# A change to a kernel

A Trainium2 kernel in raw Bass. Each change is traced through the code before it is run; then its result is given, and at the end why.

## The inputs

From the reference program:

~~~python
kernel_name = 'mk_seq_postln_d1_jaxref_r4_3487b8'
~~~

The reference program's inputs, by name, type and shape:

~~~text
L0_attn_x: float32 [8, 512, 256]
L0_attn_c_attn_w: float32 [768, 256]
L0_attn_c_attn_b: float32 [768]
L0_attn_q2l_w: float32 [32, 16]
L0_attn_q2l_b: float32 [32]
L0_attn_kv2l_w: float32 [32, 16]
L0_attn_kv2l_b: float32 [32]
L0_attn_l2o_w: float32 [16, 32]
L0_attn_l2o_b: float32 [16]
L0_attn_wqk_w: float32 [32, 32]
L0_attn_wqk_b: float32 [32]
L0_attn_cproj_w: float32 [256, 256]
L0_attn_cproj_b: float32 [256]
L0_ffn_norm_g: float32 [256]
L0_ffn_norm_b: float32 [256]
L0_ffn_slot_g: float32 [256]
L0_ffn_slot_b: float32 [256]
L0_ffn_scale: float32 [1]
L0_ffn_slot_embeds: float32 [16, 64, 256]
L0_ffn_Wg: float32 [16, 256, 512]
L0_ffn_bg: float32 [16, 512]
L0_ffn_Wu: float32 [16, 256, 512]
L0_ffn_bu: float32 [16, 512]
L0_ffn_Wd: float32 [16, 512, 256]
L0_ffn_bd: float32 [16, 256]
~~~

## The kernel

This version passes the check below. Parts that the changes do not touch are left out, as marked.

~~~python
import concourse.bass as bass
from concourse import mybir
B, T, C = 8, 512, 256
H, HD, L = 16, 16, 32
E, S, F, DO = 16, 64, 512, 256
P = 128
GH = P // L
G = H // GH
NT = T // P
NC = C // P
NS = E * S // P
NF = F // P
NP = E // 2
TERMS = 3
KS_ROWS = TERMS * L
EPS = 1e-5
SCALE = float(L) ** -0.5
MASKED = -1e30
RSQRT_MAGIC = 1597463007.0
NEWTON = 3
RING = 3
QUAD = 4
GROUP_SLOTS = 8
SPAN = G * GROUP_SLOTS
MAX_UNITS = ((0, 0, 4), (1, 0, 4), (2, 0, 2), (2, 2, 2), (3, 0, 2), (3, 2, 2))
EXP_UNITS = ((0, 0, 2), (0, 2, 2), (1, 0, 2), (1, 2, 2), (2, 0, 4), (3, 0, 4))
EXP_LAST = (1, 3, 4, 5)
STACK = tuple((n, h) for n in range(TERMS) for h in range(GH))
STACK_SHARES = (STACK[0::2], STACK[1::2])
SHARED_STACKS = 1
ROPE_TURNED = (("sin", 0, 0),)
EARLY_FILLERS = 8
FILLERS = {("lat", 0, 0): 4}
PV_WITH = (1, 1, 3, 3)
UNIT_SLOTS = GROUP_SLOTS / len(MAX_UNITS)
PE_AT = {"lat": -20.25, "wqk": -9.25, "max": 0.0, "neg": 11.0, "exp": 13.25, "v": 14.55, "pv": 15.75, "yT": 28.75, "yTT": 53.5, "cproj": 58.5, "wv": -10.384, "seT": 5.624}
ACT_AT = {"stack": -9.0, "xth": -30.5, "lat": -22.0, "khi": -12.85, "qhi": -9.6, "neg": 9.57, "exp": 11.74, "y": 22.25, "yTT": 52.85, "apply": 76.25, "wlat": -30.402, "senorm": -2.024, "seT": 7, "seh": 9.429}
DVE_AT = {"xtl": -32.0, "blat": -28.9, "kvrows": -28.8, "slotg": -28.781, "shuffle": -21.3, "cos": -17.25, "qlo": -10.0, "max": -3.11, "negmax": 6.05, "v": 11.5, "yT": 26.15, "cproj": 55.1, "ln": 56.75, "wlat": -30.314, "wv": -17.071, "sestat": -23.24, "sescale": -7.5, "sel": 9.985}
POOL_AT = {"sin": -26.06, "add": -23.69, "klo": -21.92, "mask": 2.69, "bias": 42.5}
SP_AT = {"xt": -52.5, "x": 28.5, "stack": -22.15, "store": 83.25}
PE_EARLY = {("lat", 0, 1): -11.099, ("lat", 0, 2): -6.473, ("lat", 0, 3): 2.93, ("wqk", 0, 0): -9.817, ("wqk", 0, 1): -5.784, ("wqk", 0, 2): 5.42, ("v", 0): 14.309}
ACT_EARLY = {("lat", 0, 1): -17.39, ("lat", 0, 2): -6.025, ("lat", 0, 3): 2.059, ("khi", 0, 0): -14.377, ("khi", 0, 1): -5.841, ("khi", 0, 2): 5.453, ("qhi", 0, 0): -13.3, ("qhi", 0, 1): -4.402, ("qhi", 0, 2): 4.692, ("xth", 1): 1.5, ("stack", 0, 0): -6.105}
DVE_EARLY = {("shuffle", 0, 0): -18.709, ("shuffle", 0, 1): -12.839, ("shuffle", 0, 2): -6.098, ("cos", 0, 0): -18.483, ("cos", 0, 1): -8.794, ("cos", 0, 2): 0.11, ("qlo", 0, 0): -11.852, ("qlo", 0, 1): -3.193, ("qlo", 0, 2): 3.507, ("xtl", 1): 0.126, ("v", 0): 11.369}
POOL_EARLY = {("sin", 0, 0): -27.356, ("sin", 0, 1): -14.142, ("sin", 0, 2): -12.276, ("add", 0, 0): -20.727, ("add", 0, 1): -14.137, ("add", 0, 2): -5.746, ("klo", 0, 0): -20.699, ("klo", 0, 1): -12.957, ("klo", 0, 2): -2.743}
SP_EARLY = {("stack", 0, 0): -23.836, ("stack", 0, 1): -10.032, ("stack", 0, 2): -1.655}
def order(at, front=(), last=(), join=(), early={}):
    todo = []
    def add(slot, step):
        todo.append((early.get(step, slot + at[step[0]]), len(todo), step))
# ... lines 50 to 76 left out
            if 0 <= b < B:
                left = join[n] if n < len(join) else 0
                while len(attention) > left:
                    steps.append(attention.pop(0))
                steps.append((name, b, *more))
                n += 1
    return steps + attention
def fills(steps):
    free, left = list(range(RING)), [0] * QUAD
    slot_of, turn_of = {}, {}
    last = max(n for n, s in enumerate(steps) if s[0] in MISC_STEPS + ("pv",))
    for n, s in enumerate(steps):
        if n == last:
            free.insert(0, RING)
        if s[0] in PAIR_STEPS:
            r = free.pop(0)
            free.append(r)
            slot_of[s], turn_of[s] = r, left[r]
            left[r] += 1
    return slot_of, turn_of, left
PE_FRONT = (
    ("sumT", -1, 1), ("topT", 0), ("c2", 0, 0), ("zT", 1), ("c2", 0, 1), ("topB", 0), ("sumB", -1, 1), ("slots", -1, 1), ("s1", 1, 0),
    ("c2", 0, 2), ("c2", 0, 3), ("s1", 1, 1), ("sumT", 0, 0), ("s1", 1, 2), ("s1", 1, 3), ("sumB", 0, 0), ("slots", 0, 0),
)
ACT_FRONT = (
    ("c2", 0, 0), ("c2", 0, 1), ("xn", 1), ("e", 0, 0), ("e", 0, 1), ("sumB", -1, 1), ("zh", 1), ("e", 0, 2), ("c2", 0, 2), ("s1", 1, 0),
    ("c2", 0, 3), ("e", 0, 3), ("s1", 1, 1), ("s1", 1, 2), ("s1", 1, 3), ("sumB", 0, 0),
)
DVE_FRONT = (
    ("sumT", -1, 1), ("topT", 0), ("zT", 1), ("sub", 0, 0), ("sub", 0, 1), ("xn", 1), ("sub", 0, 2), ("sub", 0, 3), ("slots", -1, 1),
    ("s1", 1, 0), ("s1", 1, 1), ("sumT", 0, 0), ("s1", 1, 2), ("s1", 1, 3), ("rows", 1), ("slots", 0, 0),
)
POOL_FRONT = (
    ("lo", 0, 0), ("lo", 0, 1), ("sum", 0, 0), ("lo", 0, 2), ("zl", 1), ("lo", 0, 3), ("sum", 0, 1),
)
SP_FRONT = (("c2", 0, 0), ("c2", 0, 1), ("slots", -1, 1), ("z", 2), ("slots", 0, 0), ("c2", 0, 2), ("c2", 0, 3))
PE_LAST = (
    ("topT", 0), ("c2", 0, 0), ("sumT", -1, 1), ("topB", 0), ("sumB", -1, 1), ("slots", -1, 1), ("c2", 0, 1), ("slots", 0, 0),
    ("sumT", 0, 0), ("sumB", 0, 0), ("c2", 0, 2), ("c2", 0, 3), ("slots", 0, 1), ("sumT", 0, 1), ("sumB", 0, 1),
)
ACT_LAST = (
    ("c2", 0, 0), ("e", 0, 0), ("e", 0, 1), ("sumB", -1, 1), ("e", 0, 2), ("c2", 0, 1), ("e", 0, 3), ("weight", 0, 1), ("sumB", 0, 0),
    ("weight", 0, 2), ("c2", 0, 2), ("weight", 0, 3), ("c2", 0, 3), ("sumB", 0, 1), ("weight", 0, 0),
)
DVE_LAST = (
    ("topT", 0), ("sumT", -1, 1), ("sub", 0, 0), ("sub", 0, 1), ("sub", 0, 2), ("sub", 0, 3), ("slots", -1, 1), ("sumT", 0, 0),
    ("slots", 0, 0), ("weight", 0, 1), ("weight", 0, 3), ("sumT", 0, 1), ("slots", 0, 1), ("weight", 0, 0),
)
POOL_LAST = (
    ("lo", 0, 0), ("lo", 0, 1), ("sum", 0, 0), ("lo", 0, 2), ("lo", 0, 3), ("sum", 0, 1),
)
SP_LAST = (("weight", 0, 1), ("weight", 0, 2), ("weight", 0, 3), ("slots", -1, 1), ("slots", 0, 0), ("weight", 0, 0), ("weight", 1, 0),
           ("c2", 0, 0), ("c2", 0, 1), ("c2", 0, 2), ("c2", 0, 3), ("slots", 0, 1))
PE_JOIN = (20, 8, 4, 3, 1)
ACT_JOIN = (11, 7, 4, 2, 1, 1, 1, 1, 1, 1, 1, 1, 1, 1, 1, 1, 1, 1, 1, 1, 1, 1, 1, 1, 1, 1, 1, 1, 1, 1, 1, 1, 1, 1, 1, 1, 1)
DVE_JOIN = (5, 4, 4, 3, 2, 2)
SP_JOIN = (5, 4, 2, 2, 2, 2, 2, 2, 2, 2, 2, 1, 1, 1)
POOL_JOIN = ()
PAIR_STEPS = ("lat", "max", "exp", "v", "yTT", "cproj", "wv", "seT", "zT", "s1", "topT", "topB", "sumT", "sumB", "c2", "slots")
MISC_STEPS = ("wqk", "neg", "yT")
def block_kernel(nc, a, out):
    f32, f32r, bf16, i32 = mybir.dt.float32, mybir.dt.float32r, mybir.dt.bfloat16, mybir.dt.int32
    ALU, ACT, AX = mybir.AluOpType, mybir.ActivationFunctionType, mybir.AxisListType
    pe_steps = order(PE_AT, PE_FRONT, PE_LAST, PE_JOIN, PE_EARLY)
    slot_of, turn_of, FILLS = fills(pe_steps)
    misc_no = {s: n for n, s in enumerate(s for s in pe_steps if s[0] in MISC_STEPS)}
    x1_dram = nc.dram_tensor("x1_dram", (B, P, NT * C), f32).ap()
    z_dram = nc.dram_tensor("z_dram", (B, P, NT * C), f32).ap()
    c2_dram = nc.dram_tensor("c2_dram", (B, P, NS * T), f32).ap()
    sl_dram = nc.dram_tensor("sl_dram", (E, P, NC, B, S), f32).ap()
    KB = 1024
    at = [(nc.sbuf_base + 63) // 64 * 64]
    def place(name, shape, dt, offset=None):
        size = 2 if dt == bf16 else 4
        for n in shape[1:]:
            size *= n
        size = (size + 31) // 32 * 32
        base = at[0] if offset is None else offset
        if offset is None:
            at[0] += size
        assert base + size <= nc.sbuf_usable_end, (name, base + size)
        return nc.alloc_sbuf_tensor_at(name, shape, dt, offset=base)
# ... lines 159 to 162 left out
    nb_ = place("nb_", [P, NC], f32)
# ... lines 164 to 245 left out
    def rows_of(i):
        s1s.append(place(f"s1s{i}", [P, NT, E * S], f32))
        c1.append(place(f"c1{i}", [P, NT, E * S], f32))
    def dispatch_of(i):
        dh.append(place(f"dh{i}", [P, NT, 512], f32r))
        dl.append(place(f"dl{i}", [P, NT, 512], f32r))
# ... lines 252 to 259 left out
    sls = [place(f"sls{i}", [P, NC, 512], f32) for i in range(2)]
# ... lines 261 to 263 left out
    wg, wu, wd, sl = ([place(f"{n}0", shape, f32)] for n, shape in
                      (("wg", [P, NC, F]), ("wu", [P, NC, F]), ("wd", [P, NF, DO]), ("sl", [P, NC, B * S])))
# ... lines 266 to 276 left out
    slh, sll = ([place(f"{n}0", [P, NC, B * S], f32r)] for n in ("slh", "sll"))
# ... lines 278 to 296 left out
    c2 = [place(f"c2{i}", [P, NS, T], f32, raw_at[i]) for i in range(2)]
# ... lines 298 to 304 left out
    ring = [nc.alloc_psum_tensor(f"ring{r}", [P, 2, 512], f32) for r in range(RING)]
    tail = nc.alloc_psum_tensor("tail", [P, 2, 512], f32)
    misc, ybank = tail[:, 0, :], tail[:, 1, :]
    pairs = ring + [tail]
    sem = nc.alloc_semaphore
# ... lines 310 to 315 left out
    pair_drained = [sem(f"pair_drained{r}") for r in range(QUAD)]
# ... lines 317 to 323 left out
    max_placed = [sem(f"max_placed{g}") for g in range(G)]
    neg_ready = sem("neg_ready")
    masked = sem("masked")
    ln_ready, applied = sem("ln_ready"), sem("applied")
    x1_stored, z_stored = sem("x1_stored"), sem("z_stored")
    dve_chain = sem("dve_chain")
    z_loaded = [sem(f"z_loaded{i}") for i in range(2)]
    z_high, z_low, xn_high, xn_low = sem("z_high"), sem("z_low"), sem("xn_high"), sem("xn_low")
    s1_max, rows_ready = sem("s1_max"), sem("rows_ready")
    topped, shifted, e_made, d_low, summed = (sem(n) for n in ("topped", "shifted", "e_made", "d_low", "summed"))
    c2_stored, sl_stored = [sem(f"c2_stored{k}") for k in range(4)], [sem(f"sl_stored{h}") for h in range(2)]
    waited = sem("waited")
    w_loaded = [[sem(f"w_loaded{i}_{k}") for k in range(4)] for i in range(2)]
    bias_loaded = [sem(f"bias_loaded{i}") for i in range(2)]
    w_high, w_low, w_low_pool = sem("w_high"), sem("w_low"), sem("w_low_pool")
    gated, hid_high, hid_low = sem("gated"), sem("hid_high"), sem("hid_low")
    down_filled, down_drained = sem("down_filled"), sem("down_drained")
    eo_placed = [sem(f"eo_placed{i}") for i in range(2)]
    c2_loaded = [[sem(f"c2_loaded{i}_{k}") for k in range(NS // 2)] for i in range(2)]
    x1_loaded = [sem(f"x1_loaded{i}") for i in range(2)]
    c2_used = sem("c2_used")
    acc_filled, acc_drained = [sem(f"acc_filled{i}") for i in range(2)], [sem(f"acc_drained{i}") for i in range(2)]
    scale_ready, out_ready = sem("scale_ready"), sem("out_ready")
    out_stored = [sem(f"out_stored{i}") for i in range(2)]
    def slot(step):
        return slot_of[step]
    def fill_count(step, done=1):
        return turn_of[step] + done
    def misc_count(step, done=1):
        return misc_no[step] + done
    def last_read(engine, g):
        read = ("exp", B - 1, g, len(EXP_UNITS) - 1)
        engine.wait_ge(pair_filled[slot(read)], fill_count(read))
    def stack_rows(engine, g, n, h):
        rows = slice(h * L, (h + 1) * L)
        parts = (slice(1, 3), slice(0, 4, 2), slice(1, 4, 2))[n]
        engine.dma_start(fp(qks[n * L:(n + 1) * L, g, :, h, :]), fp(stg[g % 2][rows, parts, :])).then_inc(stacked[g], 16)
    def group(b, g, done=1):
        return b * G + g + done
    def bcast(ap, shape):
        return ap.to_broadcast(shape)
    def heads_of(tile, heads, n):
        if heads == 2:
            return tile[:, :, 0:n]
        return tile[:, :, :].rearrange("p k s -> p (k s)")[:, 0:heads * n].rearrange("p (h n) -> p h n", n=n)
    FIRST_SPLITS = (1, 2, 3, 0)
    GBD_DVE, LOW_DVE, BLAT_DVE, ROWS_DVE, STAT_DVE, WV_DVE = 1, 5, 9, 11, 15, 16
    SE_DVE = WV_DVE + 2 + 3 * NEWTON + 1
    MASK_READY, POOL_SETUP = 8, 10
    IN_LAT, IN_SMALL, IN_ROPE, IN_SG, IN_SE, IN_TAIL = 5, 7, 2, 3, 1, 4
    ATTN_CHAIN, COMBINE_CHAIN = G + G + 3 + 1 + 3 * NEWTON, 13
    CHAIN = B * ATTN_CHAIN + B * 2
    cos2, sin2 = (bcast(t[:, :].unsqueeze(1), [P, 2, T]) for t in (cos, sin))
    GU_FIRST = (slot(("slots", B - 1, 1)) + 1) % RING
    GU_FILLS = [len(range((r - GU_FIRST) % RING, 2 * NF, RING)) for r in range(RING)]
    gu_filled = [sem(f"gu_filled{r}") for r in range(RING)]
    gu_drained = [sem(f"gu_drained{r}") for r in range(RING)]
    def gu_slot(i, f):
        return (i * NF + f + GU_FIRST) % RING
    def gu_count(p, i, f, done=1):
        r = gu_slot(i, f)
        return p * GU_FILLS[r] + (i * NF + f) // RING + done
    acc = ((ring[gu_slot(1, 1)], tail), (ring[gu_slot(1, 2)], ring[gu_slot(1, 3)]))
    last_down = ring[gu_slot(1, 2)]
    EARLY = 3
    HALVES = (range(0, NT // 2), range(NT // 2, NT))
    def mm3(dst, lh, ll, rh, rl, first, last):
        nc.tensor.matmul(dst, lh, rh, start=first, stop=False)
        nc.tensor.matmul(dst, ll, rh, start=False, stop=False)
        return nc.tensor.matmul(dst, lh, rl, start=False, stop=last)
    def fp(ap):
        return ap.bitcast(f32)
    def first(p):
        return isinstance(p, int) and p == 0
    def apart(engine):
        engine.sem_inc(waited, 1)
    def repeat(engine, round_, n):
        round_(0)
        with engine.Fori(1, n) as i:
            round_(i)
    with nc.Block() as block:
        @block.sync
        def _(sp):
            def x_t(b):
                sp.dma_start(xt[b % 2][:, :, :], a["x_t"][b, :, :].rearrange("(c p) t -> p c t", p=P)).then_inc(xt_loaded[b % 2], 16)
# ... lines 409 to 417 left out
            sp.dma_start(l2b[:, :], a["l2o_bias"]).then_inc(in_small, 16)
            sp.dma_start(se[:, :, :], a["slots"].rearrange("(n p) d -> p n d", p=P)).then_inc(in_se, 16)
            x_t(1)
            sp.dma_start(cw[:, :, :], a["cproj_t"].rearrange("(c p) n -> p c n", p=P)).then_inc(in_tail, 16)
            sp.dma_start(cpb[:, :], bcast(a["cproj_b"], [P, C])).then_inc(in_tail, 16)
            sp.dma_start(ng[:, :], a["norm_g"]).then_inc(in_tail, 16)
            sp.dma_start(nb_[:, :], a["norm_b"]).then_inc(in_tail, 16)
            def load_z(b):
                sp.wait_ge(z_stored, (b + 1) * 16)
                sp.dma_start(z[b % 2][:, :, :], z_dram[b, :, :]).then_inc(z_loaded[b % 2], 16)
            def load_weight(p, i, k):
                e = 2 * p + i
                dst, src = (
                    (sl[i], sl_dram[e, :, :, :, :].rearrange("p c b s -> p c (b s)")),
                    (wg[i], a["wg"][e, :, :].rearrange("(c p) f -> p c f", p=P)),
                    (wu[i], a["wu"][e, :, :].rearrange("(c p) f -> p c f", p=P)),
                    (wd[i], a["wd"][e, :, :].rearrange("(c p) f -> p c f", p=P)),
                )[k]
                sp.dma_start(dst[:, :, :], src).then_inc(w_loaded[i][k], 16)
            def load_bias(p, i):
                e = 2 * p + i
                sp.dma_start(bias_e[i][:, :], a["bias_e"][e, :, :]).then_inc(bias_loaded[i], 16)
                sp.dma_start(bdb[i][:, :], bcast(a["bd"][e, :, :], [P, DO])).then_inc(bias_loaded[i], 16)
            for st in order(SP_AT, SP_FRONT, SP_LAST, SP_JOIN, SP_EARLY):
# ... lines 442 to 451 left out
                elif name == "stack":
# ... lines 453 to 455 left out
                    if b:
                        done = ("exp", b - 1, g, len(EXP_UNITS) - 1)
                        sp.wait_ge(pair_filled[slot(done)], fill_count(done))
                    for n, h in STACK_SHARES[0] if group(b, g, 0) < SHARED_STACKS else STACK:
                        stack_rows(sp, g, n, h)
# ... lines 461 to 468 left out
                        load_z(b)
                    else:
                        sp.wait_ge(pair_filled[slot(("zT", b - 2))], fill_count(("zT", b - 2)))
                        sp.wait_ge(z_low, b - 1)
                        load_z(b)
                    if b == B - 1:
                        sp.wait_ge(x1_stored, B * 16)
                        for k in range(1, 4):
                            load_weight(0, 1, k)
                        for i in range(2):
                            load_bias(0, i)
                elif name == "c2":
                    n = st[2]
                    sp.wait_ge(pair_drained[slot(st)], fill_count(st))
                    sp.dma_start(c2_dram[b, :, 2 * n * T:2 * (n + 1) * T], c2s[n][:, :, :]).then_inc(c2_stored[n], 16)
                elif name == "weight":
                    if st == ("weight", 0, 1):
                        read = ("s1", B - 1, NT - 1)
                        sp.wait_ge(pair_filled[slot(read)], fill_count(read))
                    elif st[2] == 0:
                        sp.wait_ge(sl_stored[0], B * NC * 16)
                    load_weight(0, b, st[2])
                elif name == "slots":
                    h = st[2]
                    sp.wait_ge(pair_drained[slot(st)], fill_count(st))
                    for d in range(NC):
                        dst = sl_dram[h * (E // 2):(h + 1) * (E // 2), :, d, b, :].rearrange("e p s -> p e s")
                        sp.dma_start(dst, sls[h][:, d, :].rearrange("p (e s) -> p e s", s=S)).then_inc(sl_stored[h], 16)
            def reload(p, i):
                n = 2 * p + i
                for count, k in ((1, 0), (2, 1)):
                    sp.wait_ge(w_low, 3 if first(p) and i == 0 else 3 * n + count)
                    apart(sp)
                    load_weight(p + 1, i, k)
                sp.wait_ge(w_low_pool, n + 1)
                apart(sp)
                load_weight(p + 1, i, 2)
                sp.wait_ge(w_low, 3 * n + 3)
                apart(sp)
                load_weight(p + 1, i, 3)
            def place_eo(p, i):
                sp.wait_ge(down_drained, 2 * p + i + 1)
                apart(sp)
                for r in range(2):
                    sp.dma_start(eo[i * S:(i + 1) * S, p, r::2, :], est[i][r * S:(r + 1) * S, :, :]).then_inc(eo_placed[i], 16)
            sp.wait_ge(sl_stored[1], B * NC * 16)
            for k in range(4):
                sp.wait_ge(c2_stored[k], B * 16)
            def pair(p):
                reload(p, 0)
                if not first(p):
                    place_eo(p - 1, 1)
                    load_bias(p, 1)
                reload(p, 1)
                place_eo(p, 0)
                load_bias(p + 1, 0)
            repeat(sp, pair, NP - 1)
            def load_c2(q, i, k):
                b = 2 * q + i
                sp.dma_start(c2[i][:, 2 * k:2 * k + 2, :], c2_dram[b, :, 2 * k * T:2 * (k + 1) * T].rearrange("p (n t) -> p n t", n=2)).then_inc(c2_loaded[i][k], 16)
            def load_x1(q, i):
                sp.dma_start(x1b[i][:, :, :], x1_dram[2 * q + i, :, :]).then_inc(x1_loaded[i], 16)
            def store(q, i, tiles=range(NT), part=0):
                b = 2 * q + i
                ts = slice(tiles[0], tiles[-1] + 1)
                sp.wait_ge(out_ready, b + part + 1)
                apart(sp)
                sp.dma_start(out[b, :, :].rearrange("(n p) c -> p n c", p=P)[:, ts, :], y3[i][:, ts, :]).then_inc(out_stored[i], 16)
            place_eo(NP - 2, 1)
            load_bias(NP - 1, 1)
            for i in range(2):
                if i == 0:
                    sp.wait_ge(w_low, 3 * (E - 1))
                    sp.wait_ge(w_low_pool, E - 1)
                else:
# ... lines 544 to 569 left out
        def _(pool):
# ... lines 571 to 583 left out
            pool.wait_ge(pool_ready, 9)
            nc.gpsimd.memset(fp(qks[KS_ROWS:KS_ROWS + 2, :, 1, :, :]), 1.0).then_inc(pool_ready, 1)
            pool.wait_ge(pool_ready, POOL_SETUP)
            pool.wait_ge(setup_dve, GBD_DVE)
# ... lines 588 to 594 left out
            for st in order(POOL_AT, POOL_FRONT, POOL_LAST, POOL_JOIN, POOL_EARLY):
                name, b = st[:2]
                if name == "sin":
                    g = st[2]
                    if st in ROPE_TURNED:
                        src = ("lat", b, g)
                        pool.wait_ge(pair_drained[slot(src)], fill_count(src))
                        nc.gpsimd.tensor_tensor(out=rope[:, :, :], in0=lat[:, :, :], in1=cos2, op=ALU.mult).then_inc(cosed, 1)
                    else:
# ... lines 604 to 611 left out
                elif name == "klo":
                    g = st[2]
                    pool.wait_ge(k_high, group(b, g))
                    nc.gpsimd.tensor_tensor(out=stg[g % 2][:, 3, :], in0=rope[:, 1, :], in1=fp(stg[g % 2][:, 2, :]),
                                            op=ALU.subtract).then_inc(k_low, 1)
                elif name == "mask":
                    g, j = st[2:]
                    for u, unit in enumerate(EXP_UNITS):
                        if unit[0] == j:
                            done = ("exp", b, g, u)
                            pool.wait_ge(pair_drained[slot(done)], fill_count(done))
                    m = pt[j][:, :, 0:P]
                    nc.gpsimd.affine_select(out=m, in_=m, compare_op=ALU.is_ge, fill=0.0, base=0,
# ... lines 625 to 651 left out
            def split_low(p, i):
                n = 2 * p + i
                pool.wait_ge(w_high, n * 4 + (FIRST_SPLITS.index(2) + 1 if first(p) and i == 0 else 3))
                nc.gpsimd.tensor_tensor(out=wul[i][:, :, :], in0=wu[i][:, :, :], in1=fp(wuh[i][:, :, :]), op=ALU.subtract).then_inc(w_low_pool, 1)
            def expert(p, i, more):
                if more:
                    split_low(p + i, 1 - i)
                for f in range(NF):
                    n = (2 * p + i) * NF + f
                    pool.wait_ge(hid_high, n + 1)
                    nc.gpsimd.tensor_tensor(out=hl[:, f, :], in0=hid[f % 2][:, :], in1=fp(hh[:, f, :]), op=ALU.subtract).then_inc(hid_low, 1)
            split_low(0, 0)
            def pair(p):
                for i in range(2):
                    expert(p, i, True)
# ... lines 667 to 670 left out
        def _(act):
# ... lines 672 to 680 left out
            def split_high(p, i, k):
                act.wait_ge(w_loaded[i][k], (p + 1) * 16)
                if k == 0:
                    for c in range(NC):
                        last = nc.scalar.activation(slh[i][:, c, :], sl[i][:, c, :], ACT.Identity, bias=nb_[:, c:c + 1])
                else:
                    last = nc.scalar.activation(highs[i][k][:, :, :], raw[i][k][:, :, :], ACT.Copy)
                last.then_inc(w_high, 1)
            for st in order(ACT_AT, ACT_FRONT, ACT_LAST, ACT_JOIN, ACT_EARLY):
# ... lines 690 to 718 left out
                elif name == "seT":
                    c = st[2]
                    act.wait_ge(full, fill_count(st))
                    nc.scalar.activation(seT[:, c, :].rearrange("p (k s) -> p k s", k=2), tile[:, :, :], ACT.Identity,
                                         bias=sb_[:, c:c + 1], scale=sg[:, c:c + 1]).then_inc(empty, 1)
                elif name == "seh":
                    c = st[2]
                    done = ("seT", b, c)
                    act.wait_ge(pair_drained[slot(done)], fill_count(done))
                    nc.scalar.activation(seh[:, c, :], seT[:, c, :], ACT.Copy).then_inc(se_high, 1)
                elif name == "khi":
# ... lines 730 to 733 left out
                elif name == "qhi":
                    g = st[2]
                    act.wait_ge(misc_filled, misc_count(("wqk", b, g)))
                    if group(b, g, 0) == 0:
                        act.wait_ge(in_small, IN_SMALL * 16)
                    nc.scalar.activation(stg[g % 2][:, 1, :], misc[:, :], ACT.Identity, bias=bwq[:, 0:1]).then_inc(q_high, 1)
                elif name == "stack":
                    g = st[2]
# ... lines 742 to 746 left out
                elif name == "neg":
# ... lines 748 to 751 left out
                    if b:
                        done = ("exp", b - 1, g, len(EXP_UNITS) - 1)
                        act.wait_ge(pair_filled[slot(done)], fill_count(done))
                    act.wait_ge(misc_drained, misc_count(st))
                    act.dma_start(fp(qks[KS_ROWS:KS_ROWS + 2, g, 0, :, :]), fp(mts[g % 2][:, :])).then_inc(max_placed[g], 16)
                elif name == "exp":
                    j, h, heads = EXP_UNITS[st[3]]
# ... lines 759 to 781 left out
                elif name == "xn":
                    act.wait_ge(pair_drained[slot(("zT", b))], fill_count(("zT", b)))
                    if b:
                        for t in range(NT):
# ... lines 786 to 794 left out
                elif name == "s1":
# ... lines 796 to 810 left out
                    elif b >= 2 and n == 0:
                        read = ("topB", b - 2)
                        act.wait_ge(pair_drained[slot(read)], fill_count(read))
                    nc.scalar.activation(s1s[b % 2][:, n, :].rearrange("p (k s) -> p k s", k=2), tile[:, :, :], ACT.Copy)
                    nc.scalar.activation(c1[b % 2][:, n, :].rearrange("p (k s) -> p k s", k=2), tile[:, :, :], ACT.Exp,
                                         bias=m1[:, b % 2, n:n + 1], accum_out=cs[:, b % 2, n:n + 1]).then_inc(empty, 1)
                elif name == "e":
                    u = st[2]
# ... lines 819 to 821 left out
                    else:
                        act.wait_ge(pair_drained[slot(("topB", b))], fill_count(("topB", b)))
                    if b:
                        read = ("slots", b - 1, h)
# ... lines 826 to 832 left out
                elif name == "sumB":
                    h = st[2]
                    act.wait_ge(full, fill_count(st))
                    act.wait_ge(sl_stored[h], b * NC * 16)
                    if b == 0:
                        read = ("cproj", B - 1)
                        act.wait_ge(pair_filled[slot(read)], fill_count(read))
                    nc.scalar.activation(sls[h][:, 1, :], tile[:, 0, :], ACT.Copy).then_inc(empty, 1)
                elif name == "c2":
                    n = st[2]
                    act.wait_ge(full, fill_count(st))
                    act.wait_ge(c2_stored[n], b * 16)
                    if b == 0 and n < 2:
                        last_read(act, 0)
                    elif b == 0:
                        act.wait_ge(y_filled, B * G)
                        act.wait_ge(misc_filled, misc_count(("yT", B - 1, G - 1)))
                    nc.scalar.activation(c2s[n][:, :, :], tile[:, :, :], ACT.Copy).then_inc(empty, 1)
                elif name == "weight":
                    if st == ("weight", 0, 1):
                        read = ("topB", B - 2)
                        act.wait_ge(pair_drained[slot(read)], fill_count(read))
                    split_high(0, b, st[2])
            def gelu(p, i, f):
                act.wait_ge(gu_filled[gu_slot(i, f)], gu_count(p, i, f))
                if f == 0:
                    act.wait_ge(bias_loaded[i], (p + 1) * 32)
                nc.scalar.activation(gate[f % 2][:, :], ring[gu_slot(i, f)][:, 0, :], ACT.Gelu, bias=bias_e[i][:, f:f + 1]).then_inc(gated, 1)
            def hid_split(p, i, f):
                if f == 0 and not (first(p) and i == 0):
                    act.wait_ge(down_filled, 2 * p + i)
                act.wait_ge(gu_drained[gu_slot(i, f)], gu_count(p, i, f))
                nc.scalar.activation(hh[:, f, :], hid[f % 2][:, :], ACT.Copy).then_inc(hid_high, 1)
            def expert(p, i, more):
# ... lines 867 to 884 left out
            def pair(p):
                for i in range(2):
                    expert(p, i, True)
# ... lines 888 to 890 left out
            def scale(q, i, tiles=range(NT), part=0):
                b = 2 * q + i
                act.wait_ge(scale_ready, b + part + 1)
                for k in tiles:
                    last = nc.scalar.activation(y3[i][:, k, :], y3[i][:, k, :], ACT.Identity, bias=nmr3[i][:, k:k + 1], scale=r3_[i][:, k:k + 1])
                last.then_inc(out_ready, 1)
            def combine_two(q):
                scale(q, 0)
                scale(q, 1)
# ... lines 900 to 904 left out
        def _(dve):
            count = [0]
            def link(ins):
                count[0] += 1
                ins.then_inc(setup_dve, 1)
                dve.wait_ge(setup_dve, count[0])
            def rsqrt(link, var, v, y, t):
                link(nc.vector.tensor_scalar(out=v, in0=var, scalar1=EPS, scalar2=None, op0=ALU.add))
                rsqrt_of(link, v, y, t)
            def rsqrt_of(link, v, y, t):
                link(nc.vector.tensor_scalar(out=y.bitcast(i32), in0=v.bitcast(i32), scalar1=-0.5, scalar2=RSQRT_MAGIC, op0=ALU.mult, op1=ALU.add))
                for _ in range(NEWTON):
                    link(nc.vector.scalar_tensor_tensor(out=t, in0=y, scalar=-0.5, in1=y, op0=ALU.mult, op1=ALU.mult))
                    link(nc.vector.tensor_tensor(out=t, in0=t, in1=v, op=ALU.mult))
                    link(nc.vector.scalar_tensor_tensor(out=y, in0=t, scalar=1.5, in1=y, op0=ALU.add, op1=ALU.mult))
# ... lines 920 to 923 left out
            def blink(ins):
                chain[0] += 1
                ins.then_inc(dve_chain, 1)
                dve.wait_ge(dve_chain, chain[0])
# ... lines 928 to 930 left out
            def split_low(p, i, k):
                dve.wait_ge(w_high, (2 * p + i) * 4 + (FIRST_SPLITS.index(k) if first(p) and i == 0 else k) + 1)
                if k == 0:
                    for c in range(NC):
                        last = nc.vector.scalar_tensor_tensor(out=sll[i][:, c, :], in0=sl[i][:, c, :], scalar=nb_[:, c:c + 1],
                                                              in1=fp(slh[i][:, c, :]), op0=ALU.add, op1=ALU.subtract)
                else:
                    last = nc.vector.tensor_tensor(out=lows[i][k][:, :, :], in0=raw[i][k][:, :, :], in1=fp(highs[i][k][:, :, :]), op=ALU.subtract)
                last.then_inc(w_low, 1)
            for st in order(DVE_AT, DVE_FRONT, DVE_LAST, DVE_JOIN, DVE_EARLY):
                name, b = st[:2]
# ... lines 942 to 944 left out
                if name == "xtl":
                    dve.wait_ge(x_high, b + 1)
                    nc.vector.tensor_tensor(out=xtl[b % 2][:, :, :], in0=xt[b % 2][:, :, :], in1=fp(xth[b % 2][:, :, :]), op=ALU.subtract).then_inc(x_low, 1)
                elif name == "v":
                    dve.wait_ge(full, fill_count(st))
# ... lines 950 to 981 left out
                elif name == "wv":
# ... lines 983 to 985 left out
                    nc.vector.tensor_copy(bv[:, :], tile[:, 0, C:2 * C])
                    nc.vector.tensor_tensor(out=wvl[:, :, :], in0=tile[:, :, 0:C], in1=fp(wvh[:, :, :]), op=ALU.subtract).then_inc(empty, 1)
                elif name == "sestat":
                    dve.wait_ge(in_se, IN_SE * 16)
# ... lines 990 to 1010 left out
                elif name == "cos":
                    g, src = st[2], ("lat", b, st[2])
                    if ("sin", b, g) in ROPE_TURNED:
# ... lines 1014 to 1019 left out
                        continue
                    dve.wait_ge(pair_drained[slot(src)], fill_count(src))
                    dve.wait_ge(k_low, group(b, g, 0))
                    if group(b, g, 0):
# ... lines 1024 to 1026 left out
                elif name == "qlo":
                    g = st[2]
                    dve.wait_ge(q_high, group(b, g))
                    nc.vector.scalar_tensor_tensor(out=stg[g % 2][:, 0, :], in0=misc[:, :], scalar=bwq[:, 0:1],
                                                   in1=fp(stg[g % 2][:, 1, :]), op0=ALU.add, op1=ALU.subtract).then_inc(misc_drained, 1)
                elif name == "max":
                    g = st[2]
# ... lines 1034 to 1037 left out
                elif name == "negmax":
                    g = st[2]
                    for r in range(QUAD):
                        done = [fill_count(s) for s in (("max", b, g, u) for u in range(len(MAX_UNITS))) if slot(s) == r]
                        if done:
                            dve.wait_ge(pair_drained[r], max(done))
                    blink(nc.vector.scalar_tensor_tensor(out=negmax[:, g, 0, :, :].bitcast(f32r), in0=mx[:, g, :, :], scalar=-1.0,
                                                         in1=zeros[:, :, :], op0=ALU.mult, op1=ALU.add))
                    nc.vector.scalar_tensor_tensor(out=negmax[:, g, 1, :, :].bitcast(f32r), in0=mx[:, g, :, :], scalar=-1.0,
                                                   in1=negmax[:, g, 0, :, :], op0=ALU.mult, op1=ALU.subtract).then_inc(neg_ready, 1)
                elif name == "yT":
                    g = st[2]
# ... lines 1050 to 1062 left out
                elif name == "ln":
                    src = ("cproj", b)
                    dve.wait_ge(pair_drained[slot(src)], fill_count(src))
                    for k in range(NT):
                        last = nc.vector.bn_stats(stats[:, k, :], x[b % 2][:, k, :])
# ... lines 1068 to 1087 left out
                elif name == "xn":
                    dve.wait_ge(xn_high, b + 1)
                    nc.vector.tensor_tensor(out=xnl[:, :, :], in0=xn[:, :, :], in1=fp(xnh[:, :, :]), op=ALU.subtract).then_inc(xn_low, 1)
                elif name == "s1":
                    n = st[2]
# ... lines 1093 to 1096 left out
                    else:
                        most = xn[:, :, :].rearrange("p c t -> p (c t)")
                        if n == 1:
                            src = ("s1", b, 0)
                            dve.wait_ge(pair_drained[slot(src)], fill_count(src))
                        else:
                            dve.wait_ge(topped, 3 * b + n - 1)
                        nc.vector.tensor_tensor(out=most, in0=s1s[b % 2][:, 0, :] if n == 1 else most, in1=tile[:, :, :].rearrange("p k s -> p (k s)"),
                                                op=ALU.max).then_inc(topped, 1)
                elif name == "rows":
                    for t in range(NT):
                        done = ("s1", b, t)
                        dve.wait_ge(pair_drained[slot(done)], fill_count(done))
                    nc.vector.reciprocal(rowsum_r[:, b, :], cs[:, b % 2, :]).then_inc(rows_ready, 1)
                elif name == "topT":
# ... lines 1112 to 1114 left out
                elif name == "sub":
# ... lines 1116 to 1125 left out
                    nc.vector.tensor_tensor(out=e2[u][:, :, :], in0=s1s[b % 2][:, rows, h * 512:(h + 1) * 512],
                                            in1=bcast(pairs[slot(src)][:, h, :].unsqueeze(1), [P, 2, 512]),
                                            op=ALU.add).then_inc(shifted if u < 3 else pair_drained[slot(src)], 1)
                elif name == "sumT":
                    n = slice(st[2] * 4, st[2] * 4 + 4)
                    dve.wait_ge(full, fill_count(st))
                    blink(nc.vector.tensor_reduce(out=es[:, n], in_=tile[:, 0, :].rearrange("p (j q) -> p j q", q=P), axis=AX.X, op=ALU.add))
                    nc.vector.reciprocal(res[:, n], es[:, n]).then_inc(empty, 1)
                elif name == "slots":
                    h = st[2]
                    dve.wait_ge(full, fill_count(st))
                    dve.wait_ge(sl_stored[h], b * NC * 16)
                    if b == 0:
                        read = ("cproj", B - 1)
                        dve.wait_ge(pair_filled[slot(read)], fill_count(read))
                    dve.wait_ge(pair_drained[slot(("sumB", b, h))], fill_count(("sumB", b, h)))
                    for d in range(NC):
                        last = nc.vector.scalar_tensor_tensor(out=sls[h][:, d, :], in0=tile[:, d, :], scalar=ng[:, d:d + 1], in1=sls[h][:, 1, :],
                                                              op0=ALU.mult, op1=ALU.mult)
                    last.then_inc(empty, 1)
                elif name == "weight":
                    split_low(0, b, st[2])
            assert chain[0] == CHAIN, chain[0]
            def hidden(p, i, f):
                n = (2 * p + i) * NF
                dve.wait_ge(gated, n + f + 1)
                dve.wait_ge(hid_low, n + max(f - 1, 0))
                nc.vector.scalar_tensor_tensor(out=hid[f % 2][:, :], in0=ring[gu_slot(i, f)][:, 1, :], scalar=bias_e[i][:, NF + f:NF + f + 1],
                                               in1=gate[f % 2][:, :], op0=ALU.add, op1=ALU.mult).then_inc(gu_drained[gu_slot(i, f)], 1)
            def drain_down(p, i, tile=tail):
                dve.wait_ge(down_filled, 2 * p + i + 1)
                dve.wait_ge(eo_placed[i], p * 32)
                for m in range(2):
                    last = nc.vector.tensor_tensor(out=est[i][:, 2 * m:2 * m + 2, :], in0=tile[:, m, :].rearrange("p (q o) -> p q o", q=2),
                                                   in1=bcast(bdb[i][:, :].unsqueeze(1), [P, 2, DO]), op=ALU.add)
                last.then_inc(down_drained, 1)
# ... lines 1162 to 1176 left out
            def pair(p):
                for i in range(2):
                    expert(p, i, True)
# ... lines 1180 to 1187 left out
                def clink(ins):
                    chain[0] += 1
                    ins.then_inc(dve_chain, 1)
                    dve.wait_ge(dve_chain, CHAIN + (b + part) * COMBINE_CHAIN + chain[0])
                    apart(dve)
# ... lines 1193 to 1212 left out
            def combine_two(q):
                norm_out(q, 0)
                norm_out(q, 1)
# ... lines 1216 to 1220 left out
        def _(pe):
            def fill(bank, n):
                for _ in range(n):
                    nc.tensor.matmul(bank, identb[:, :], maskb[:, :, :], start=True, stop=True)
# ... lines 1225 to 1241 left out
            for st in pe_steps:
                name, b = st[:2]
                if name in PAIR_STEPS:
                    tile = pairs[slot(st)]
                    full = pair_filled[slot(st)]
                    pe.wait_ge(pair_drained[slot(st)], fill_count(st, 0))
                    if (slot(st), fill_count(st)) == (RING, 1):
                        pe.wait_ge(misc_drained, len(misc_no))
                        pe.wait_ge(y_drained, B * G)
                elif name in MISC_STEPS:
# ... lines 1252 to 1284 left out
                elif name == "v":
                    if b == 0:
                        pe.wait_ge(pair_drained[slot(("wv", 0))], fill_count(("wv", 0)))
                    for t in range(NT):
                        rows = slice(t * P, (t + 1) * P)
# ... lines 1290 to 1327 left out
                elif name == "pv":
                    g, j = st[2:]
                    pe.wait_ge(masked, group(b, g, 0) * NT + j + 1)
                    if j == 0:
                        pe.wait_ge(y_drained, group(b, g, 0))
                        if g == 0:
                            pe.wait_ge(pair_drained[slot(("v", b))], fill_count(("v", b)))
                    for h in range(GH):
                        last = nc.tensor.matmul(ybank[h * L:(h + 1) * L, j * P:T], va[:, j, g * GH + h, :], pt[j][:, h, 0:T - j * P],
# ... lines 1337 to 1350 left out
                elif name == "cproj":
                    src = ("yTT", b)
                    pe.wait_ge(pair_drained[slot(src)], fill_count(src))
                    if b == 0:
                        pe.wait_ge(in_tail, IN_TAIL * 16)
# ... lines 1356 to 1384 left out
                elif name == "topB":
                    src = ("topT", b)
                    pe.wait_ge(pair_drained[slot(src)], fill_count(src))
                    for n in range(NS):
                        last = nc.tensor.transpose(tile[:, n // 4, n % 4 * P:(n % 4 + 1) * P], bcast(m2[:, n:n + 1], [P, P]), ident[:, :])
# ... lines 1390 to 1396 left out
                elif name == "sumB":
                    h = st[2]
                    src = ("sumT", b, h)
                    pe.wait_ge(pair_drained[slot(src)], fill_count(src))
                    for j in range(4):
                        last = nc.tensor.transpose(tile[:, 0, j * P:(j + 1) * P], bcast(res[:, 4 * h + j:4 * h + j + 1], [P, P]), ident[:, :])
                    last.then_inc(full, 1)
                elif name == "c2":
                    n = st[2]
                    if n == 0:
                        for t in range(NT):
                            src = ("s1", b, t)
                            pe.wait_ge(pair_drained[slot(src)], fill_count(src))
                    for k in range(2):
                        for t in range(NT):
                            last = nc.tensor.transpose(tile[:, k, t * P:(t + 1) * P], c1[b % 2][:, t, (2 * n + k) * P:(2 * n + k + 1) * P], ident[:, :])
                    last.then_inc(full, 1)
                elif name == "slots":
                    h = st[2]
                    pe.wait_ge(d_low, 4 * b + 2 * h + 2)
                    if h == 0:
                        pe.wait_ge(z_low, b + 1)
                    for d in range(NC):
                        for t in range(NT):
                            last = mm3(tile[:, d, :], zh[b % 2][:, t, d * P:(d + 1) * P], zl[b % 2][:, t, d * P:(d + 1) * P], dh[h][:, t, :], dl[h][:, t, :],
                                       t == 0, t == NT - 1)
                    last.then_inc(full, 1)
            def gate_up(p, i, f):
                r = gu_slot(i, f)
                pe.wait_ge(gu_drained[r], gu_count(p, i, f, 0))
                if first(p) and i * NF + f < RING:
                    pe.wait_ge(pair_drained[r], FILLS[r])
                if f == 0:
                    pe.wait_ge(w_low, 3 if first(p) and i == 0 else (2 * p + i) * 3 + 2)
                    pe.wait_ge(w_low_pool, 2 * p + i + 1)
                cols = slice(f * P, (f + 1) * P)
                for k, (wh, wlo) in enumerate(((wgh[i], wgl[i]), (wuh[i], wul[i]))):
                    for c in range(NC):
                        last = mm3(ring[r][:, k, :], wh[:, c, cols], wlo[:, c, cols], slh[i][:, c, :], sll[i][:, c, :], c == 0, c == NC - 1)
                last.then_inc(gu_filled[r], 1)
            def down_step(p, i, tile=tail):
                n = 2 * p + i
                pe.wait_ge(hid_low, (n + 1) * NF)
                pe.wait_ge(w_low, (n + 1) * 3)
                pe.wait_ge(down_drained, n)
                if first(p) and i == 0:
                    pe.wait_ge(pair_drained[RING], FILLS[RING])
                for m in range(B // 2):
                    rows = slice(m * P, (m + 1) * P)
# ... lines 1446 to 1449 left out
            def pair(p):
                for i in range(2):
                    gate_up(p, i, 0)
                    gate_up(p, i, 1)
                    if i == 1:
                        down_step(p, 0)
                    elif not first(p):
                        down_step(p - 1, 1)
                    gate_up(p, i, 2)
                    gate_up(p, i, 3)
# ... lines 1460 to 1486 left out
            def combine_two(q):
                for i in range(2):
                    pe.wait_ge(acc_drained[i], q)
                    apart(pe)
                    combine(q, i)
# ... lines 1492 to 1499 left out
def kernel(**inputs):
# ... lines 1501 to 1503 left out
    def blocks(v):
        return np.ascontiguousarray(v.reshape(-1, P).T)
# ... lines 1506 to 1515 left out
    arrays = {
        "x": n["x"], "x_t": n["x"].transpose(0, 2, 1), "c_attn_w": n["c_attn_w"],
        "b_qk": blocks(n["c_attn_b"][0:2 * C]), "b_v": blocks(n["c_attn_b"][2 * C:3 * C]),
        "cos_t": np.tile(np.cos(angle), (GH, 1)), "sin_t": np.tile(np.sin(angle) * sign, (GH, 1)),
        "wl": wl, "wq": wq, "b_lat": np.stack([np.tile(n["q2l_b"], GH), np.tile(n["kv2l_b"], GH)], axis=1), "b_wq": np.tile(n["wqk_b"], GH)[:, None],
        "kv_rows": np.tile(n["kv2l_w"], (1, P // HD)), "kv2l_b": n["kv2l_b"],
        "l2o_rows": np.tile(n["l2o_w"].T, (1, P // HD)), "l2o_bias": np.tile(n["l2o_b"], P // HD)[None, :],
# ... lines 1523 to 1529 left out
    aps = {k: nc.dram_tensor(f"in_{k}", v.shape, mybir.dt.from_np(v.dtype), kind="ExternalInput").ap() for k, v in arrays.items()}
    out = nc.dram_tensor("out", (B, T, C), mybir.dt.float32, kind="ExternalOutput").ap()
# ... lines 1532 to 1535 left out
~~~

## The check

Each version is built for the chip and then run in the instruction-level simulator with its race detector on. The run must end, and the outputs must be finite and agree with the reference within bounds. A version can fail by a data race, a semaphore race, a deadlock, NaN or inf, wrong values, a read of memory that it has not written, or a refusal by the build. The simulator fills memory that was never written with NaN and refuses most reads of bytes that still belong to an earlier tile. The race detector takes semaphore waits and drains, with what follows from them, as order. Queue order serves between TensorE's matmuls and transposes, except in the row-tile case below; on another engine it does not order a compute instruction's write after an earlier compute instruction's read, whatever the distance. It also counts as data races, when nothing orders them, two engines on one PSUM bank and 32-partition quadrant, reads included; two matmuls from different row tiles of one tiling mode into one bank and quadrant; and two Pool instructions in which different Q7 cores both read or both write the same 16 partitions, the cores being counted from each operand's start partition. A wait on an engine's compute instruction covers its earlier compute instructions. Most reads of SBUF or PSUM bytes last written under another tensor's name are refused, padding included.

## Change 1, to the kernel above

~~~diff
--- before.py
+++ after.py
@@ -89,7 +89,8 @@
         if n == last:
             free.insert(0, RING)
         if s[0] in PAIR_STEPS:
-            r = free.pop(0)
+            r = LAST_SLOTS.get(s, free[0])
+            free.remove(r)
             free.append(r)
             slot_of[s], turn_of[s] = r, left[r]
             left[r] += 1
@@ -112,26 +113,28 @@
 SP_FRONT = (("c2", 0, 0), ("c2", 0, 1), ("slots", -1, 1), ("z", 2), ("slots", 0, 0), ("c2", 0, 2), ("c2", 0, 3))
 PE_LAST = (
     ("topT", 0), ("c2", 0, 0), ("sumT", -1, 1), ("topB", 0), ("sumB", -1, 1), ("slots", -1, 1), ("c2", 0, 1), ("slots", 0, 0),
-    ("sumT", 0, 0), ("sumB", 0, 0), ("c2", 0, 2), ("c2", 0, 3), ("slots", 0, 1), ("sumT", 0, 1), ("sumB", 0, 1),
+    ("sumT", 0, 0), ("slots", 0, 1), ("sumB", 0, 0), ("c2", 0, 2), ("sumT", 0, 1), ("c2", 0, 3), ("sumB", 0, 1),
 )
 ACT_LAST = (
-    ("c2", 0, 0), ("e", 0, 0), ("e", 0, 1), ("sumB", -1, 1), ("e", 0, 2), ("c2", 0, 1), ("e", 0, 3), ("weight", 0, 1), ("sumB", 0, 0),
-    ("weight", 0, 2), ("c2", 0, 2), ("weight", 0, 3), ("c2", 0, 3), ("sumB", 0, 1), ("weight", 0, 0),
+    ("c2", 0, 0), ("e", 0, 0), ("e", 0, 1), ("sumB", -1, 1), ("e", 0, 2), ("c2", 0, 1), ("e", 0, 3), ("weight", 0, 1),
+    ("weight", 0, 2), ("weight", 0, 3), ("early", 0), ("sumB", 0, 0), ("c2", 0, 2), ("late", 0), ("c2", 0, 3), ("sumB", 0, 1),
 )
 DVE_LAST = (
-    ("topT", 0), ("sumT", -1, 1), ("sub", 0, 0), ("sub", 0, 1), ("sub", 0, 2), ("sub", 0, 3), ("slots", -1, 1), ("sumT", 0, 0),
-    ("slots", 0, 0), ("weight", 0, 1), ("weight", 0, 3), ("sumT", 0, 1), ("slots", 0, 1), ("weight", 0, 0),
+    ("topT", 0), ("sumT", -1, 1), ("sub", 0, 0), ("sub", 0, 1), ("sub", 0, 2), ("sub", 0, 3), ("slots", -1, 1), ("weight", 0, 1),
+    ("sumT", 0, 0), ("weight", 0, 3), ("early", 0), ("slots", 0, 0), ("late", 0), ("sumT", 0, 1), ("slots", 0, 1),
 )
 POOL_LAST = (
     ("lo", 0, 0), ("lo", 0, 1), ("sum", 0, 0), ("lo", 0, 2), ("lo", 0, 3), ("sum", 0, 1),
 )
-SP_LAST = (("weight", 0, 1), ("weight", 0, 2), ("weight", 0, 3), ("slots", -1, 1), ("slots", 0, 0), ("weight", 0, 0), ("weight", 1, 0),
+SP_LAST = (("weight", 0, 1), ("weight", 0, 2), ("weight", 0, 3), ("early", 0), ("slots", -1, 1), ("slots", 0, 0), ("weight", 1, 0),
            ("c2", 0, 0), ("c2", 0, 1), ("c2", 0, 2), ("c2", 0, 3), ("slots", 0, 1))
 PE_JOIN = (20, 8, 4, 3, 1)
 ACT_JOIN = (11, 7, 4, 2, 1, 1, 1, 1, 1, 1, 1, 1, 1, 1, 1, 1, 1, 1, 1, 1, 1, 1, 1, 1, 1, 1, 1, 1, 1, 1, 1, 1, 1, 1, 1, 1, 1)
 DVE_JOIN = (5, 4, 4, 3, 2, 2)
 SP_JOIN = (5, 4, 2, 2, 2, 2, 2, 2, 2, 2, 2, 1, 1, 1)
 POOL_JOIN = ()
+LAST_SLOTS = {("slots", B - 1, 0): 0, ("sumT", B - 1, 0): 1, ("slots", B - 1, 1): 2, ("sumB", B - 1, 0): 1, ("c2", B - 1, 2): 3, ("sumT", B - 1, 1): 1,
+              ("c2", B - 1, 3): 3, ("sumB", B - 1, 1): 1}
 PAIR_STEPS = ("lat", "max", "exp", "v", "yTT", "cproj", "wv", "seT", "zT", "s1", "topT", "topB", "sumT", "sumB", "c2", "slots")
 MISC_STEPS = ("wqk", "neg", "yT")
 def block_kernel(nc, a, out):
@@ -336,6 +339,7 @@
     w_loaded = [[sem(f"w_loaded{i}_{k}") for k in range(4)] for i in range(2)]
     bias_loaded = [sem(f"bias_loaded{i}") for i in range(2)]
     w_high, w_low, w_low_pool = sem("w_high"), sem("w_low"), sem("w_low_pool")
+    early_loaded, early_high = sem("early_loaded"), sem("early_high")
     gated, hid_high, hid_low = sem("gated"), sem("hid_high"), sem("hid_low")
     down_filled, down_drained = sem("down_filled"), sem("down_drained")
     eo_placed = [sem(f"eo_placed{i}") for i in range(2)]
@@ -367,6 +371,7 @@
             return tile[:, :, 0:n]
         return tile[:, :, :].rearrange("p k s -> p (k s)")[:, 0:heads * n].rearrange("p (h n) -> p h n", n=n)
     FIRST_SPLITS = (1, 2, 3, 0)
+    READY = (B - 1) * S
     GBD_DVE, LOW_DVE, BLAT_DVE, ROWS_DVE, STAT_DVE, WV_DVE = 1, 5, 9, 11, 15, 16
     SE_DVE = WV_DVE + 2 + 3 * NEWTON + 1
     MASK_READY, POOL_SETUP = 8, 10
@@ -481,6 +486,9 @@
                     n = st[2]
                     sp.wait_ge(pair_drained[slot(st)], fill_count(st))
                     sp.dma_start(c2_dram[b, :, 2 * n * T:2 * (n + 1) * T], c2s[n][:, :, :]).then_inc(c2_stored[n], 16)
+                elif name == "early":
+                    sp.wait_ge(sl_stored[0], (B - 1) * NC * 16)
+                    sp.dma_start(sl[0][:, :, 0:READY], sl_dram[0, :, :, 0:B - 1, :].rearrange("p c b s -> p c (b s)")).then_inc(early_loaded, 16)
                 elif name == "weight":
                     if st == ("weight", 0, 1):
                         read = ("s1", B - 1, NT - 1)
@@ -848,6 +856,17 @@
                         act.wait_ge(y_filled, B * G)
                         act.wait_ge(misc_filled, misc_count(("yT", B - 1, G - 1)))
                     nc.scalar.activation(c2s[n][:, :, :], tile[:, :, :], ACT.Copy).then_inc(empty, 1)
+                elif name == "early":
+                    act.wait_ge(early_loaded, 16)
+                    for c in range(NC):
+                        last = nc.scalar.activation(slh[0][:, c, 0:READY], sl[0][:, c, 0:READY], ACT.Identity, bias=nb_[:, c:c + 1])
+                    last.then_inc(early_high, 1)
+                elif name == "late":
+                    done = ("slots", B - 1, 0)
+                    act.wait_ge(pair_drained[slot(done)], fill_count(done))
+                    for c in range(NC):
+                        last = nc.scalar.activation(slh[0][:, c, READY:], sls[0][:, c, 0:S], ACT.Identity, bias=nb_[:, c:c + 1])
+                    last.then_inc(w_high, 1)
                 elif name == "weight":
                     if st == ("weight", 0, 1):
                         read = ("topB", B - 2)
@@ -1143,6 +1162,17 @@
                         last = nc.vector.scalar_tensor_tensor(out=sls[h][:, d, :], in0=tile[:, d, :], scalar=ng[:, d:d + 1], in1=sls[h][:, 1, :],
                                                               op0=ALU.mult, op1=ALU.mult)
                     last.then_inc(empty, 1)
+                elif name == "early":
+                    dve.wait_ge(early_high, 1)
+                    for c in range(NC):
+                        nc.vector.scalar_tensor_tensor(out=sll[0][:, c, 0:READY], in0=sl[0][:, c, 0:READY], scalar=nb_[:, c:c + 1],
+                                                       in1=fp(slh[0][:, c, 0:READY]), op0=ALU.add, op1=ALU.subtract)
+                elif name == "late":
+                    dve.wait_ge(w_high, len(FIRST_SPLITS))
+                    for c in range(NC):
+                        last = nc.vector.scalar_tensor_tensor(out=sll[0][:, c, READY:], in0=sls[0][:, c, 0:S], scalar=nb_[:, c:c + 1],
+                                                              in1=fp(slh[0][:, c, READY:]), op0=ALU.add, op1=ALU.subtract)
+                    last.then_inc(w_low, 1)
                 elif name == "weight":
                     split_low(0, b, st[2])
             assert chain[0] == CHAIN, chain[0]
@@ -1413,11 +1443,12 @@
                     last.then_inc(full, 1)
                 elif name == "slots":
                     h = st[2]
-                    pe.wait_ge(d_low, 4 * b + 2 * h + 2)
                     if h == 0:
                         pe.wait_ge(z_low, b + 1)
                     for d in range(NC):
                         for t in range(NT):
+                            if d == 0 and t % 2 == 0:
+                                pe.wait_ge(d_low, 4 * b + 2 * h + t // 2 + 1)
                             last = mm3(tile[:, d, :], zh[b % 2][:, t, d * P:(d + 1) * P], zl[b % 2][:, t, d * P:(d + 1) * P], dh[h][:, t, :], dl[h][:, t, :],
                                        t == 0, t == NT - 1)
                     last.then_inc(full, 1)
~~~

### Trace

1. Hunks in order.
- `fills`: slot from `LAST_SLOTS.get(s, free[0])`, then `free.remove(r)`.
- Lists: PE_LAST, ACT_LAST, DVE_LAST reordered; `early` and `late` steps added. `("weight", 0, 0)` leaves ACT_LAST, DVE_LAST and SP_LAST; SP keeps `("weight", 1, 0)`.
- `LAST_SLOTS`: fixed PSUM pairs for eight steps of batch 7.
- New semaphores `early_loaded`, `early_high`; `READY = 7*64 = 448`.
- SP `early`: DMA into `sl[0][:, :, 0:448]`, increments `early_loaded`.
- ACT `early`/`late`: write `slh[0]`, increment `early_high` and `w_high`.
- DVE `early`/`late`: write `sll[0]`, the second increments `w_low`.
- PE `slots`: `d_low` wait split into halves.

2. Slots. Can `free.remove(r)` fail, or a refill close a cycle? Pair RING enters at the last `yT`/`pv`, so by PE_LAST all four pairs are in `free`, and each remove finds its value. Counting: 440 attention steps, less yTT and cproj, plus wv, two seT and, by PE_JOIN, four front steps gives 445 before the insertion (taking the left-out body of `order` to read as its visible end does); 445 % 3 = 1, so `free` is [3, 1, 2, 0]. Three steps and 116 front steps later it is [0, 3, 1, 2]. Then topT 0, c2(7,0) 3, sumT(6,1) 1, topB 2, sumB(6,1) 0, slots(6,1) 3, c2(7,1) 1. The pinned steps follow: slots(7,0) on 0 after sumB(6,1); sumT(7,0) on 1 after c2(7,1); slots(7,1) on 2 after topB; sumB(7,0) on 1 after sumT(7,0); c2(7,2) on 3 after slots(6,1). Every predecessor is drained by an engine step listed earlier than what depends on it. No cycle here, even if the rotation starts elsewhere.

3. Later users of the pairs. `GU_FIRST = (2 + 1) % 3 = 0`, so the first gate_up fills are rings 0, 1, 2, each waiting `pair_drained[r]` up to `FILLS[r]`. `acc` becomes (ring 2, tail) and (ring 0, ring 1), still four distinct pairs. Closed.

4. `d_low` in PE `slots`. For b=7, h=0: at t=0 the wait is 29, at t=2 it is 30; for h=1, 31 and 32. The old single wait was 30 and 32. The moved waits occur in d=0, before the half that uses the tiles, and d=1 follows both. Closed.

5. `w_high` and `w_low`. ACT order: weight 1, 2, 3, then `late`: 1, 2, 3, 4, matching FIRST_SPLITS (1, 2, 3, 0). DVE: weight 1 waits 1, weight 3 waits 3, `late` waits `len(FIRST_SPLITS)` = 4. `w_low` goes 1, 2, 3, so PE's first `w_low` wait of 3 still means the slot operand is done. DVE `early` increments nothing, yet precedes `late` on the same engine, and by the check a wait on the later covers the earlier. Closed.

6. `late` sources. ACT waits `pair_drained[slot(("slots", 7, 0))]`, raised by DVE's last write of `sls[0]`. Columns 0:64 of `sls[0][:, c, :]` are expert 0, matching `(e s)` in the store. The concurrent SP store only reads. DVE `late` follows its own `sls[0]` writes through ACT's `w_high`. The source operands are SBUF fp32 with [P,1] scalars: legal.

7. `early` source. SP waits `sl_stored[0] >= 7*2*16 = 224`. The batch 7 store is a later step on SP, so only batches 0 to 6 can supply the count. Does any step SP needs wait on ACT's `early`? SP reaches it after weights 1 to 3, which wait for s1(7,3); ACT and DVE produced that earlier. Closed. Whether `sl[0]`, `slh[0]` or `sll[0]` overlay live buffers is decided in the left-out placement lines; no claim is made.

8. The removed SP step. `("weight", 0, 0)` ran `load_weight(0, 0, 0)`, whose DMA ends in `.then_inc(w_loaded[i][k], 16)`, raising `w_loaded[0][0]` to 16. Its replacement increments `early_loaded` instead. Does anything restore the 16? ACT `late` increments only `w_high`; the batch-loading loop handles `load_weight(0, 1, k)` with i=1; `("weight", 1, 0)` raises `w_loaded[1][0]`. Nothing added raises `w_loaded[0][0]`.

9. Who waits on it? `split_high(p, i, k)` has `act.wait_ge(w_loaded[i][k], (p + 1) * 16)`, unchanged. For expert 0 that call is gone for k=0. For expert 2 (p=1, i=0, k=0) it needs 32. The increments: SP `reload(0, 0)` runs `load_weight(1, 0, 0)`, +16. That is the first increment now, so the semaphore stands at 16. Before the change it stood at 16 + 16 = 32.

10. Can the next load fill the gap? `reload(1, 0)` issues `load_weight(2, 0, 0)` only after `sp.wait_ge(w_low, 3 * n + 1)` with n=2, which is 7. `w_low` 7 comes from DVE `split_low(1, 0, 0)`: 3 from expert 0, 3 from expert 1, then this one. That DVE step waits `w_high >= 2*4 + 0 + 1 = 9`, the very increment `split_high(1, 0, 0)` would give. So ACT waits for 32, the load that would supply it comes behind SP's wait for `w_low` 7, and DVE waits for `w_high` 9: a closed ring. ACT's `expert` body is partly left out, but expert 2's slots must be split into `slh[0]` through `split_high`, and the later `w_high` counts of four per expert include it.

11. The other weight counts hold: k=1, 2, 3 for i=0 still load once each at the join, and i=1 is complete. Only `w_loaded[0][0]` is short.

12. Weighing. The first pair of experts has its operands, so the run reaches the split for expert 2 with the arithmetic intact as far as printed. There ACT stalls on every schedule, since the missing 16 depends on no timing. An overlay race in left-out placement stays merely possible. The forecast is a hang at `act.wait_ge(w_loaded[0][0], 32)`.

Verdict before the run: it deadlocks (chance of passing: 4 in 100).

### Result

The version deadlocked.

~~~text
DeadlockException: Deadlock detected!
simulate(): machine quiescent with 17 timeline(s) still parked — deadlock:
  core 0 I-12762: parked on SemWait { wait: SyncWait { sync_type: semaphore, id: 220, ant_name: Some("gu_drained0"), wait_mode: sem_ge_reg, wait_value: None, wait_reg: Some("PE_tmp_12053") }, receive_overhead_ns: 12 }
  core 0 I-2022: parked on SemWait { wait: SyncWait { sync_type: semaphore, id: 186, ant_name: Some("w_high"), wait_mode: sem_ge_imm, wait_value: Some(11), wait_reg: None }, receive_overhead_ns: 35 }
  core 0 I-3759: parked on SemWait { wait: SyncWait { sync_type: semaphore, id: 176, ant_name: Some("w_loaded0_0"), wait_mode: sem_ge_imm, wait_value: Some(32), wait_reg: None }, receive_overhead_ns: 8 }
[cut]
~~~

## Trying a fix

Steps 8 to 10 found this: ACT's `w_loaded0_0` wait for 32 lacks the 16 of the dropped load, and `w_high` 11 is Pool's `split_low(1, 0)`. The message is cut. The early DMA replaces that load, so it should raise `w_loaded[0][0]`; `early_loaded` then goes.

~~~diff
--- before.py
+++ after.py
@@ -340,5 +340,5 @@
     bias_loaded = [sem(f"bias_loaded{i}") for i in range(2)]
     w_high, w_low, w_low_pool = sem("w_high"), sem("w_low"), sem("w_low_pool")
-    early_loaded, early_high = sem("early_loaded"), sem("early_high")
+    early_high = sem("early_high")
     gated, hid_high, hid_low = sem("gated"), sem("hid_high"), sem("hid_low")
     down_filled, down_drained = sem("down_filled"), sem("down_drained")
@@ -489,5 +489,5 @@
                 elif name == "early":
                     sp.wait_ge(sl_stored[0], (B - 1) * NC * 16)
-                    sp.dma_start(sl[0][:, :, 0:READY], sl_dram[0, :, :, 0:B - 1, :].rearrange("p c b s -> p c (b s)")).then_inc(early_loaded, 16)
+                    sp.dma_start(sl[0][:, :, 0:READY], sl_dram[0, :, :, 0:B - 1, :].rearrange("p c b s -> p c (b s)")).then_inc(w_loaded[0][0], 16)
                 elif name == "weight":
                     if st == ("weight", 0, 1):
@@ -858,5 +858,5 @@
                     nc.scalar.activation(c2s[n][:, :, :], tile[:, :, :], ACT.Copy).then_inc(empty, 1)
                 elif name == "early":
-                    act.wait_ge(early_loaded, 16)
+                    act.wait_ge(w_loaded[0][0], 16)
                     for c in range(NC):
                         last = nc.scalar.activation(slh[0][:, c, 0:READY], sl[0][:, c, 0:READY], ACT.Identity, bias=nb_[:, c:c + 1])
~~~

The early DMA makes `w_loaded[0][0]` 16 and `reload(0, 0)` makes it 32, so expert 2 splits and every later count holds. The reload waits for `w_low` 3, which follows ACT's wait for 16 through `w_high` 4, so the two increments do not race. The remaining risk is a fault that the hang hid: the placement of `sl[0]`, `slh[0]` and `sll[0]` is left out, and their early writes may meet live buffers. Chance of passing: 82 in 100.

The patched version passed the check.

The run confirms that the count was the fault and that no second one was hidden in what the check sees; the patched version was not run on a chip. The patch cures the fault: it adds no wait and gives up no part of the change except the separate name `early_loaded`. Another place to mend is ACT's `split_high`, with `p * 16` for `i` 0 and `k` 0; that was not run.

## Why change 1 failed

The rule is in the code: a wait of `(p + 1) * 16` on `w_loaded[i][k]` counts every earlier load of that buffer, so pair `p` is served only if each pair before it raised the same semaphore once. Before the change, `("weight", 0, 0)` in `SP_LAST` gave pair 0's share.

A chip would hang as well (not run): the debugging page of the Trainium skill lists unsatisfiable semaphore waits as a cause of hangs.

The trace in hindsight. The forecast was right. Steps 8 to 10 decided it. Pool's wait on `w_high` is one that the trace did not list.

Step 7 is false in "ACT and DVE produced that earlier": `full = pair_filled[slot(st)]` is raised by PE, while ACT and DVE drain the pair. Its conclusion stands.

Step 2 rests on the partly left-out `order`, step 10 on the partly left-out `expert`. The patched version settles the doubts on the pinned slots, the overlays of `sl[0]`, `slh[0]` and `sll[0]`, and the split `d_low` waits, as far as a simulator can, since it keeps them all.

To carry over. When a load step is replaced by one that signals a new semaphore, find every later wait on the old semaphore whose threshold counts loads from the start, and recount it without the removed increment.
